# A change to a kernel

A Trainium2 kernel in raw Bass. Each change is traced through the code before it is run; then its result is given, and at the end why.

## The inputs

From the reference program:

~~~python
kernel_name = 'mk_decoder_postln_d1_seqx_r8_a140e9'
~~~

The reference program's inputs, by name, type and shape:

~~~text
x: float32 [32, 100, 128]
ctx_1024: float32 [32, 1444, 128]
L0_attn_W_r: float32 [128, 128]
L0_attn_b_r: float32 [128]
L0_attn_W_k: float32 [128, 128]
L0_attn_b_k: float32 [128]
L0_attn_W_v: float32 [128, 128]
L0_attn_b_v: float32 [128]
L0_attn_W_g: float32 [128, 128]
L0_attn_b_g: float32 [128]
L0_attn_W_o: float32 [128, 128]
L0_attn_b_o: float32 [128]
L0_attn_decay: float32 [16, 1, 1]
L0_attn_eta: float32 [16, 1, 1]
L0_attn_time_mix_r: float32 [1, 1, 128]
L0_attn_time_mix_k: float32 [1, 1, 128]
L0_attn_time_mix_v: float32 [1, 1, 128]
L0_attn_time_mix_g: float32 [1, 1, 128]
L0_attn_gn_weight: float32 [128]
L0_attn_gn_bias: float32 [128]
L0_xattn_Wq: float32 [128, 128]
L0_xattn_bq: float32 [128]
L0_xattn_Wk: float32 [128, 128]
L0_xattn_bk: float32 [128]
L0_xattn_Wv: float32 [128, 128]
L0_xattn_bv: float32 [128]
L0_xattn_Wo: float32 [128, 128]
L0_xattn_bo: float32 [128]
L0_ffn_gate_w: float32 [8, 128]
L0_ffn_gate_b: float32 [8]
L0_ffn_w1: float32 [8, 128, 128]
L0_ffn_b1: float32 [8, 128]
L0_ffn_w2: float32 [8, 128, 128]
L0_ffn_b2: float32 [8, 128]
L0_ffn_w3: float32 [8, 128, 128]
L0_ffn_b3: float32 [8, 128]
~~~

## The kernel

This version passes the check below. Parts that the changes do not touch are left out, as marked.

~~~python
from contextlib import ExitStack
import concourse.bass as bass
from concourse import mybir
F32 = mybir.dt.float32
BF16 = mybir.dt.bfloat16
I32 = mybir.dt.int32
U32 = mybir.dt.uint32
ALU = mybir.AluOpType
ACT = mybir.ActivationFunctionType
AX = mybir.AxisListType
RMAX = bass.bass_isa.ReduceOp.max
B, T, C = 32, 100, 128
H, D = 16, 8
S = 1444
E, TOPK = 8, 2
G = 4
NG = B // G
GT = G * T
Q4 = 4
NQ = H // Q4
KT = (S + 127) // 128
LAST = S - (KT - 1) * 128
PAIRS = H // 2
ARENA = 41900
SLOTS = 6
K_PART = (0, 0, 0, 1, 1, 2)
Q_PART = (0, 1, 2, 0, 1, 0)
ROWS = SLOTS * 16
UNITS = 2
UC = 4 * 2 * T
KC = (482, 482, 480)
NU = KT * UNITS
SS = 3
MAXN = (D ** 0.5) * 2.0
SCORE_BOUND = 64.0
STEPS = 5
CHORES = ((1, "k0"), (5, "k1"), (9, "k2"), (17, "bound"), (19, "sums"), (21, "attn"), (23, "out"))
SPREADS = ((11, "v0"), (12, "v1"), (13, "v2"))
NCH = len(CHORES)
CHORE = {name: i for i, (_, name) in enumerate(CHORES)}
def rows_of(t):
    return LAST if t == KT - 1 else 128
def build(nc, xT, xn, ctxT, Wrkvg, brkvg, mix, WoT, vec_c, bias_t, dec_in, eta_in,
          Wq, Wk, Wv, Wxo, gate_wT, gate_b, dec_all_in, headsel_in, w1, w2, w3, b12, b3, ident_in, iota_in, out):
    with ExitStack() as ctx:
        def sb(name, shape, dt=F32):
            return ctx.enter_context(nc.sbuf_tensor(name, shape, dt))
        def sem(name):
            return ctx.enter_context(nc.semaphore(name))
        v_d = nc.dram_tensor("v_d", (B, 128, KT * C), F32).ap()
        rkv_d = nc.dram_tensor("rkv_d", (B, T, 3 * C), F32).ap()
        wkv_d = nc.dram_tensor("wkv_d", (B, T, C), F32).ap()
        qparts_d = nc.dram_tensor("qparts_d", (3, C, B * T), BF16).ap()
        kparts_d = nc.dram_tensor("kparts_d", (2, 3, C, S), BF16).ap()
        ident = sb("ident", [128, 128])
        iota = sb("iota", [128, E])
        w_now = sb("w_now", [C, 4, C])
        w_prev = sb("w_prev", [C, 4, C])
        mix_s = sb("mix_s", [C, 4])
        mixc_s = sb("mixc_s", [C, 4])
        wo_s = sb("wo_s", [C, C])
        vecc = sb("vecc", [C, 4])
        bias_s = sb("bias_s", [T, 4, C])
        dec = sb("dec", [128, Q4])
        root_eta = sb("root_eta", [T, 2 * H])
        wq_s = sb("wq_s", [C, C])
        wk_s = sb("wk_s", [C, C])
        wv_s = sb("wv_s", [C, C])
        wxo_s = sb("wxo_s", [C, C])
        gw_s = sb("gw_s", [C, E])
        gb_s = sb("gb_s", [T, E])
        eps_s = sb("eps_s", [128, 1])
        x1 = sb("x1", [T, B + 1, C])
        dec_all = sb("dec_all", [1, 2, H])
        clip_test = sb("clip_test", [1, 4, H])
        flags = sb("flags", [1, 4], I32)
        headsel = sb("headsel", [C, H])
        qabs = sb("qabs", [C, B + 2])
        kabs = sb("kabs", [C, 2])
        kbound = sb("kbound", [C, 1])
        gate = sb("gate", [T, B, C])
        arena = sb("arena", [128, ARENA])
        def view(off, n, dt=F32, rows=128):
            v = arena[0:rows, off:off + n]
            if dt != F32:
                v = v.bitcast(dt)
            return v
        at = [0]
        def carve(n):
            o = at[0]
            at[0] += n
            assert at[0] <= ARENA, at[0]
            return o
        def per_batch(v):
            return v.rearrange("p (b n) -> p b n", b=G)
        rkv = view(carve((T + 1) * 96), (T + 1) * 96).rearrange("p (t n) -> p t n", n=96)
        over_wkv = at[0]
        wkv = view(carve((T + 1) * 32), (T + 1) * 32).rearrange("p (t n) -> p t n", n=32)
        state = [view(carve(256), 256) for _ in range(2)]
        decayed = view(carve(256), 256)
        prod = [view(carve(288), 288).rearrange("p (h i j) -> p h i j", h=4, i=D) for _ in range(2)]
        upd = view(carve(256), 256)
        rprod = view(carve(256), 256)
        small = view(carve(128), 128)
        stage2 = at[0]
        at[0] = over_wkv
        xg = [per_batch(view(carve(G * (T + 1)), G * (T + 1))) for _ in range(2)]
        gsig = per_batch(view(carve(G * C), G * C, rows=T))
        kv_sq = per_batch(view(carve(G * 2 * C), G * 2 * C, rows=T))
        nrm = per_batch(view(carve(G * 2 * H), G * 2 * H, rows=T))
        assert at[0] <= over_wkv + (T + 1) * 32
        at[0] = stage2
        kst0 = carve(PAIRS * S // 2)
        kres = view(carve(KC[0]), KC[0])
        kpart = view(carve(3 * S // 2), 3 * S // 2, dt=BF16).rearrange("p (s n) -> p s n", s=3)
        over_k = at[0]
        ctx_s = [view(carve(S), S) for _ in range(2)]
        qst = [view(carve(PAIRS * T), PAIRS * T, dt=BF16, rows=ROWS).rearrange(
            "p (h e t) -> p h e t", h=PAIRS, e=2) for _ in range(2)]
        vst = [view(carve(KT * 256), KT * 256).rearrange("p (k h n) -> p k h n", k=KT, h=PAIRS) for _ in range(2)]
        over_pexp = at[0]
        pexp = [view(carve(UC), UC) for _ in range(SS)]
        vbuf = [view(carve(KT * C), KT * C) for _ in range(2)]
        over_acc = at[0]
        acc_s = view(carve(4 * T), 4 * T)
        rden = view(carve(H), H, rows=T)
        attn = view(carve(C), C, rows=T).rearrange("p (h d) -> p h d", h=H)
        attnT = view(carve(T), T)
        at[0] = kst0
        rkv_nat = [per_batch(view(carve(G * 3 * C), G * 3 * C, rows=T)) for _ in range(2)]
        nat = [per_batch(view(carve(G * 512), G * 512, rows=T)) for _ in range(2)]
        assert at[0] <= over_k
        b_rkvg = view(over_pexp, 4 * C, rows=T)
        wrkvg = view(over_acc, 4 * C).rearrange("p (w n) -> p w n", w=4)
        at[0] = 0
        natw = [per_batch(view(carve(G * C), G * C, rows=T)) for _ in range(2)]
        xin = [per_batch(view(carve(G * C), G * C, rows=T)) for _ in range(2)]
        osum = [per_batch(view(carve(G * C), G * C, rows=T)) for _ in range(2)]
        attT = [view(carve(GT), GT) for _ in range(2)]
        x1T = [view(carve(GT), GT) for _ in range(2)]
        qpart = [view(carve(3 * GT // 2), 3 * GT // 2, dt=BF16).rearrange("p (s n) -> p s n", s=3) for _ in range(2)]
        qres = view(carve(GT), GT)
        bst = view(carve(64), 64)
        assert at[0] <= over_wkv
        at[0] = 0
        kst = [view(o, PAIRS * S // 2, dt=BF16, rows=ROWS).rearrange("p (h n) -> p h n", h=PAIRS)
               for o in (kst0, carve(PAIRS * S // 2))]
        dif = [view(carve(UC), UC) for _ in range(2)]
        rmax = view(carve(2 * UC), 2 * UC)
        amax = view(carve(2 * UC), 2 * UC)
        wexp = [view(carve(E * C), E * C).rearrange("p (e n) -> p e n", e=E) for _ in range(3)]
        b12_s = view(carve(2 * E), 2 * E).rearrange("p (l e) -> p l e", l=2)
        b3_s = view(carve(C), C, rows=E)
        assert at[0] <= stage2
        at[0] = stage2
        x2, fin, pr, cw = ([view(carve(G * k), G * k, rows=T).rearrange("p (b n) -> p b n", b=G) for _ in range(2)]
                           for k in (C, C, E, E))
        x2T, h1, h2 = ([view(carve(GT), GT) for _ in range(2)] for _ in range(3))
        cwT = [view(carve(GT), GT, rows=E) for _ in range(2)]
        lg, top, topf, oh = (view(carve(G * E), G * E, rows=T).rearrange("p (b e) -> p b e", b=G) for _ in range(4))
        topi = view(carve(G * 8), G * 8, rows=T, dt=U32).rearrange("p (b e) -> p b e", b=G)
        sm3 = view(carve(128), 128, rows=T)
        ps = ctx.enter_context(nc.psum_tensor("ps", [128, 8, 512], F32))
        wrkvg_in = sem("wrkvg_in")
        consts_in = sem("consts_in")
        experts_in = sem("experts_in")
        mixed_w = sem("mixed_w")
        xg_zero = sem("xg_zero")
        xg_in = [sem(f"xg_in{i}") for i in range(2)]
        proj_done = sem("proj_done")
        bias_done = sem("bias_done")
        sig_done = sem("sig_done")
        gated = sem("gated")
        kv_squared = sem("kv_squared")
        norm2_ready = sem("norm2_ready")
        norm_ready = sem("norm_ready")
        rkv_ready = sem("rkv_ready")
        rkv_out = [sem(f"rkv_out{i}") for i in range(2)]
        rkv_in = sem("rkv_in")
        chain = sem("chain")
# ... lines 181 to 217 left out
        rmax_ready = sem("rmax_ready")
        amax_ready = sem("amax_ready")
        scored = sem("scored")
        dif_ready = sem("dif_ready")
# ... lines 222 to 245 left out
        PRE, POST = 0, 64
        PRO = 8
# ... lines 248 to 253 left out
        NCONST = 19
        def passed(eng):
            eng.sem_inc(waits_passed, 1)
        def chained(eng, sm, base):
            n = [0]
            def link(ins):
                n[0] += 1
                ins.then_inc(sm, 1)
                eng.wait_ge(sm, base + n[0])
            return link, n
        N_STEP = 13
        @block.sync
        def _(sp):
            def load_x(g):
                sp.dma_start(xg[g % 2][:, :, 1:T + 1], xT[:, g * G:(g + 1) * G, :]).then_inc(xg_in[g % 2], 16)
            def load_ctx(b, u):
                sp.dma_start(ctx_s[u][:, :], ctxT[bass.ds(b, 1)].rearrange("o c n -> (o c) n")
                             ).then_inc(ctx_in[u], 16)
# ... lines 272 to 281 left out
            def redistribute(g):
                sp.wait_ge(rkv_out[g % 2], 16 * (g // 2) + 32)
                for q in range(NQ):
                    sp.dma_start(rkv[32 * q + g * G:32 * q + g * G + G, 0:T, :].rearrange("p t (w n) -> p t w n", w=3),
                                 rkv_d[g * G:(g + 1) * G].rearrange("b t (w q n) -> q b t w n", w=3, q=NQ)[q]
                                 ).then_inc(rkv_in, 16)
# ... lines 288 to 301 left out
            def store_k(b, u):
                o = 0
                for i, w in enumerate(KC):
                    sp.wait_ge(kpart_ready, b * 3 + i + 1)
                    passed(sp)
                    sp.dma_start(kparts_d[u, :, :, o:o + w].rearrange("s c n -> c s n"), kpart[:, :, o:o + w]
                                 ).then_inc(kpart_out[i], 16)
                    o += w
            def stack_k(b, u):
                for i in range(3):
                    sp.wait_ge(kpart_out[i], 16 * (b + 1))
                    passed(sp)
                for s in range(SLOTS):
                    sp.dma_start(kst[u][16 * s:16 * s + 16, :, :],
                                 kparts_d[u, K_PART[s]].rearrange("(h p) n -> p h n", p=16)).then_inc(kst_in[u], 16)
            def move_q(src, u):
                for s in range(SLOTS):
                    for e in range(2):
                        sp.dma_start(qst[u][16 * s + 8 * e:16 * s + 8 * e + 8, :, e, :],
                                     qparts_d[Q_PART[s], :, bass.ds(src * T, T)].rearrange(
                                         "(h e p) n -> e p h n", e=2, p=8)[e]).then_inc(kst_in[u], 16)
            def load_v(b, u):
                sp.dma_start(vbuf[u][:, :], v_d[bass.ds(b, 1)].rearrange("o p n -> (o p) n")).then_inc(v_in[u], 16)
            def v_moves(b, u, nxt):
                sp.wait_ge(v_posted, b + 1)
                passed(sp)
                load_ctx(nxt, u)
                sp.wait_ge(v_copied, b + 1 + 2)
                passed(sp)
                sp.dma_start(v_d[bass.ds(b, 1)].rearrange("o p n -> (o p) n"), vbuf[u][:, :]).then_inc(v_out[u], 16)
            sp.wait_ge(chore_posted, 3)
# ... lines 333 to 349 left out
            def load_group(g, u):
                sp.dma_start(natw[u][:, :, :], wkv_d[bass.ds(g * G, G)].rearrange("b t n -> t b n")
                             ).then_inc(natw_in[u], 16)
                sp.dma_start(xin[u][:, :, :], xn[bass.ds(g * G, G)].rearrange("b t n -> t b n")
                             ).then_inc(natw_in[u], 16)
            def store_q(g, u):
                sp.wait_ge(qpart_ready, g + 1)
                passed(sp)
                sp.dma_start(qparts_d[:, :, bass.ds(g * GT, GT)].rearrange("s c n -> c s n"),
                             qpart[u][:, :, :]).then_inc(q_out[u], 16)
# ... lines 360 to 363 left out
            def q_out_x_in(g, u):
                store_q(g, u)
                sp.wait_ge(x_added, g + 2)
                passed(sp)
                load_group(g + 3, 1 - u)
            with sp.Fori(0, NG // 2 - 2) as gg:
# ... lines 370 to 383 left out
            def around(b, u, next_ctx, next_v, last):
                if next_ctx is not None:
                    sp.wait_ge(chore_posted, PRO + NCH * b)
                    passed(sp)
                    load_ctx(next_ctx, 1 - u)
                if next_v is not None:
                    sp.wait_ge(v_spread, b + 1)
                    passed(sp)
                    load_v(next_v, u)
                if not last:
                    sp.wait_ge(scored, NU * b + 1)
                    passed(sp)
                    move_q(b + 1, 1 - u)
                    stack_k(b + 1, 1 - u)
# ... lines 398 to 407 left out
            with sp.Fori(0, NG // 2) as gg:
                for u in range(2):
                    g = gg * 2 + u
                    sp.wait_ge(out_ready, g + 1)
                    passed(sp)
                    sp.dma_start(out[bass.ds(g * G, G)].rearrange("b t n -> t b n"), fin[u][:, :, :]
                                 ).then_inc(out_stored[u], 16)
# ... lines 415 to 417 left out
        def _(pe):
            def project_k(u, i):
                o = sum(KC[:i])
                return nc.tensor.matmul(ps[:, 7, 0:KC[i]], wk_s[:], ctx_s[u][:, o:o + KC[i]], start=True, stop=True)
            def project_v(b, u):
                pe.wait_ge(ctx_in[u], 8 * (b - u) + 16)
                pe.wait_ge(v_copied, b + 1)
                for t in range(KT):
                    m = rows_of(t)
                    last = nc.tensor.matmul(ps[0:m, 3 * u + t // 4, t % 4 * C:(t % 4 + 1) * C],
                                            ctx_s[u][:, t * 128:t * 128 + m], wv_s[:], start=True, stop=True)
                last.then_inc(v_posted, 1)
# ... lines 430 to 456 left out
            def output_projection(g, u):
                pe.wait_ge(natw_in[u], 16 * (g - u) + 32)
                for b in range(G):
                    last = nc.tensor.transpose(ps[:, u, b * T:(b + 1) * T], natw[u][:, b, :], ident[0:T, 0:T])
                last.then_inc(wkvT_posted, 1)
                pe.wait_ge(attT_ready, g + 1)
                for b in range(G):
                    last = nc.tensor.matmul(ps[0:T, 2 + u, b * C:(b + 1) * C], attT[u][:, b * T:(b + 1) * T], wo_s[:],
                                            start=True, stop=True)
                last.then_inc(o_posted, 1)
            def q_projection(g, u):
                pe.wait_ge(x1_ready, g + 1)
                for b in range(G):
                    last = nc.tensor.transpose(ps[:, 4 + u, b * T:(b + 1) * T], osum[u][:, b, :], ident[0:T, 0:T])
                last.then_inc(x1T_posted, 1)
                pe.wait_ge(x1T_ready, g + 1)
                nc.tensor.matmul(ps[:, 6 + u, 0:GT], wq_s[:], x1T[u][:, :], start=True, stop=True).then_inc(q_posted, 1)
# ... lines 474 to 481 left out
            def bound():
                return nc.tensor.matmul(ps[0:1, 7, 0:H], kbound[:], headsel[:], start=True, stop=True)
            def sums():
                for s in range(2):
                    for e in range(2):
                        last = nc.tensor.transpose(ps[0:T, 7, s * 256 + e * 112:s * 256 + e * 112 + 128],
                                                   acc_s[:, s * 200 + e * 100:s * 200 + e * 100 + 100], ident[:])
                return last
            def scores(u, n):
                t, slot = n // 2, n % SS
                m = rows_of(t)
                for j in range(4):
                    last = nc.tensor.matmul(ps[0:m, 2 * slot + j // 2, j % 2 * 200:j % 2 * 200 + 200],
                                            kst[u][:, n % 2 * 4 + j, t * 128:t * 128 + m],
                                            qst[u][:, n % 2 * 4 + j, :, :], start=True, stop=True)
                return last
            def pv(u, n, slot, t):
                m, un = rows_of(t), n % 2
                for j in range(4):
                    last = nc.tensor.matmul(ps[32 * j:32 * j + 32, 6, un * 200:un * 200 + 200],
                                            vst[u][0:m, t, un * 4 + j, :],
                                            pexp[slot][0:m, j * 200:j * 200 + 200],
                                            start=(n == 0), stop=(n >= NU - 2), skip_group_check=True)
                return last
            def pv_unit(b, u, n):
                if n == 0:
                    pe.wait_ge(acc_copied, b + 1)
                pe.wait_ge(exp_done, NU * (b + 1) + n + 1)
                if n >= NU - 2:
                    passed(pe)
                pv(u, n, n % SS, n // 2).then_inc(pv_done, 1)
            def chore(b, u, name):
# ... lines 514 to 529 left out
            def attention(b, u):
                pe.wait_ge(flag_ready, b + 1)
                passed(pe)
                flag = pe.value_load(flags[0:1, 1 + u:2 + u], min_val=0, max_val=1)
                pe.wait_ge(kst_in[u], (8 * (b - u) + 16) * 3 * SLOTS)
# ... lines 535 to 591 left out
            def transposed(g, u):
                pe.wait_ge(x2_ready, g + 1)
                for b in range(G):
                    last = nc.tensor.transpose(ps[:, 0, b * T:(b + 1) * T], x2[u][:, b, :], ident[0:T, 0:T])
                last.then_inc(x2T_posted, 1)
            def logits(g, u):
                pe.wait_ge(x2T_ready, g + 1)
                for b in range(G):
                    last = nc.tensor.matmul(ps[0:T, 1, b * E:(b + 1) * E], x2T[u][:, b * T:(b + 1) * T], gw_s[:],
                                            start=True, stop=True)
                last.then_inc(logits_posted, 1)
            def weighted_bias(g, u, part):
# ... lines 604 to 608 left out
                else:
                    pe.wait_ge(cwT_ready, g + 1)
                    passed(pe)
                    for b in range(G):
                        last = nc.tensor.matmul(ps[0:T, 1, b * C:(b + 1) * C], cwT[u][:, b * T:(b + 1) * T],
                                                b3_s[:, :], start=True, stop=True)
                    last.then_inc(base_posted, 1)
            def layer1(g, u, e):
                pe.wait_ge(h1_ready, g * E + e - 1 + 2)
                nc.tensor.matmul(ps[:, 2 + e % 2, 0:GT], wexp[0][:, e, :], x2T[u][:, :], start=True,
                                 stop=True).then_inc(h1_posted, 1)
            def layer2(g, u, e):
                pe.wait_ge(h1_ready, g * E + e + 1 + 2)
                nc.tensor.matmul(ps[:, 4 + e % 2, 0:GT], wexp[1][:, e, :], h1[e % 2][:, :], start=True,
                                 stop=True).then_inc(h2_posted, 1)
            def layer3(g, u, e):
                pe.wait_ge(h2_ready, g * E + e + 1)
                pe.wait_ge(h3_used, g * E + e - 1 + 2)
                for b in range(G):
                    last = nc.tensor.matmul(ps[0:T, 6 + e % 2, b * C:(b + 1) * C], h2[e % 2][:, b * T:(b + 1) * T],
                                            wexp[2][:, e, :], start=True, stop=True)
                last.then_inc(h3_posted, 1)
# ... lines 631 to 653 left out
        def _(act):
# ... lines 655 to 671 left out
            def copy_v(b, u, part):
                if part == 0:
                    act.wait_ge(v_posted, b + 1)
                    act.wait_ge(v_out[u], 8 * (b - u) + 16)
                if part < 2:
                    nc.scalar.activation(vbuf[u][:, 512 * part:512 * part + 512], ps[:, 3 * u + part, :], ACT.Copy)
                else:
                    nc.scalar.activation(vbuf[u][:, 1024:1408], ps[:, 3 * u + 2, 0:384], ACT.Copy)
                    nc.scalar.activation(vbuf[u][0:LAST, 1408:1536], ps[0:LAST, 3 * u + 2, 384:512], ACT.Copy
                                         ).then_inc(v_copied, 1)
# ... lines 682 to 693 left out
            with act.Else():
                def minus_v(t, u):
                    nc.scalar.activation(prod[u][:, :, :, D], rkv[:, bass.ds(t, 1), 64:96].rearrange(
                        "p o (h d) -> p (o h) d", d=D), ACT.Copy, scale=-1.0).then_inc(act_recur, 1)
                act.wait_ge(recur, 1)
                minus_v(0, 0)
                def decay(t, u):
                    act.wait_ge(recur, t * STEPS + 1)
                    for h in range(Q4):
                        last = nc.scalar.activation(decayed[:, 64 * h:64 * h + 64],
                                                    state[u][:, 64 * h:64 * h + 64], ACT.Copy,
                                                    scale=dec[:, h:h + 1])
                    last.then_inc(act_recur, 1)
                    minus_v(t + 1, 1 - u)
                assert 3 * B <= T and T % 2 == 0
                with act.Fori(0, B // 2) as i:
                    for k in range(6):
                        decay(6 * i + k, k % 2)
                        copy_v(2 * i + k // 3, k // 3, k % 3)
                for t in range(3 * B, T):
                    decay(t, t % 2)
            act.wait_ge(var_ready, 1)
            nc.scalar.activation(small[:, 80:84], small[:, 64:72].rearrange("p (h n) -> p h n", n=2)[:, :, 1],
                                 ACT.Sqrt, bias=eps_s[:]).then_inc(std_ready, 1)
            def scaled_wkv(g, u):
                act.wait_ge(wkvT_posted, g + 1)
                nc.scalar.activation(attT[u][:, :], ps[:, u, 0:GT], ACT.Identity, scale=vecc[:, 0:1],
                                     bias=vecc[:, 1:2]).then_inc(attT_ready, 1)
            def x1_and_q(g, u):
                act.wait_ge(var_ready, g + 2)
                nc.scalar.activation(bst[0:T, 40:44], bst[0:T, 32:40].rearrange("p (h n) -> p h n", n=2)[:, :, 1],
                                     ACT.Sqrt, bias=eps_s[0:T]).then_inc(std_ready, 1)
                act.wait_ge(x1T_posted, g + 1)
                nc.scalar.activation(x1T[u][:, :], ps[:, 4 + u, 0:GT], ACT.Copy).then_inc(x1T_ready, 1)
                act.wait_ge(q_posted, g + 1)
                act.wait_ge(q_out[u], 8 * (g - u) + 16)
                nc.scalar.activation(qpart[u][:, 0, :], ps[:, 6 + u, 0:GT], ACT.Identity, bias=vecc[:, 2:3]
                                     ).then_inc(q_high, 1)
            scaled_wkv(0, 0)
            with act.Fori(0, NG // 2 - 1) as gg:
                for u in range(2):
                    scaled_wkv(gg * 2 + u + 1, 1 - u)
                    x1_and_q(gg * 2 + u, u)
            scaled_wkv(NG - 1, 1)
            x1_and_q(NG - 2, 0)
            x1_and_q(NG - 1, 1)
            def exps(b, u):
                act.wait_ge(flag_ready, b + 1)
                passed(act)
                flag = act.value_load(flags[0:1, 1 + u:2 + u], min_val=0, max_val=1)
                with act.If(flag):
                    for n in range(NU):
                        m = rows_of(n // 2)
                        act.wait_ge(dif_ready, NU * b + n + 1)
                        act.wait_ge(pv_done, NU * b + n + 1)
                        nc.scalar.activation(pexp[n % SS][0:m, :], dif[n % 2][0:m, :], ACT.Exp,
                                             scale=float(D) ** -0.5).then_inc(exp_done, 1)
                with act.Else():
                    for n in range(NU):
                        m = rows_of(n // 2)
                        act.wait_ge(pv_done, NU * b + n + 1)
                        act.wait_ge(scored, NU * b + n + 1)
                        nc.scalar.activation(pexp[n % SS][0:m, :].rearrange("p (a n) -> p a n", a=2),
                                             ps[0:m, 2 * (n % SS):2 * (n % SS) + 2, 0:400], ACT.Exp,
                                             scale=float(D) ** -0.5).then_inc(exp_done, 1)
            with act.Fori(0, B // 2) as i:
                exps(2 * i, 0)
                exps(2 * i + 1, 1)
            def std(o):
                nc.scalar.activation(sm3[:, o + 40:o + 44],
                                     sm3[:, o + 32:o + 40].rearrange("p (h n) -> p h n", n=2)[:, :, 1],
                                     ACT.Sqrt, bias=eps_s[0:T]).then_inc(std3, 1)
            def gate_exps(g, u):
                act.wait_ge(logits_ready, g + 1)
                nc.scalar.activation(pr[u][:, :, :], lg[:, :, :], ACT.Exp).then_inc(gate_exp, 1)
            def relus(g, u, first, last):
                for e in range(E + 1):
                    if e < E:
                        act.wait_ge(h1_posted, g * E + e + 1)
                        nc.scalar.activation(h1[e % 2][:, :], ps[:, 2 + e % 2, 0:GT], ACT.Relu,
                                             bias=b12_s[:, 0, e:e + 1]).then_inc(h1_ready, 1)
                    if e >= 1:
                        act.wait_ge(h2_posted, g * E + e)
                        act.wait_ge(h3_posted, g * E + e - 2 + 2)
                        nc.scalar.activation(h2[(e - 1) % 2][:, :], ps[:, 4 + (e - 1) % 2, 0:GT], ACT.Relu,
                                             bias=b12_s[:, 1, e - 1:e]).then_inc(h2_ready, 1)
                    if e == 2 and not first:
                        act.wait_ge(var3, 2 * g + 1)
                        std(POST)
                    if e == 3 and not last:
                        act.wait_ge(var3, 2 * g + 2)
                        std(PRE)
                if not last:
                    gate_exps(g + 1, 1 - u)
            act.wait_ge(var3, 1)
            std(PRE)
            gate_exps(0, 0)
            relus(0, 0, True, False)
            with act.Fori(0, NG // 2 - 1) as gg:
                relus(gg * 2 + 1, 1, False, False)
                relus(gg * 2 + 2, 0, False, False)
            relus(NG - 1, 1, False, True)
            act.wait_ge(var3, 2 * NG)
            std(POST)
        @block.gpsimd
        def _(pool):
            for u in range(2):
                last = nc.gpsimd.memset(vbuf[u][:, (KT - 1) * C:KT * C], 0.0)
            last.then_inc(vbuf_set, 1)
            n = 0
            for u in range(2):
                nc.gpsimd.memset(qst[u][:, :, :, :], 0.0).then_inc(pool_set, 1)
                nc.gpsimd.memset(vst[u][:, :, :, :], 0.0).then_inc(pool_set, 1)
                n += 2
                pool.wait_ge(pool_set, n)
                for e in range(2):
                    nc.gpsimd.memset(vst[u][:, :, :, 16 * e + D:16 * e + D + 1], 1.0).then_inc(pool_set, 1)
                    n += 1
            for i in (1, 2):
                nc.gpsimd.memset(pexp[i][:, :], 1.0).then_inc(pool_set, 1)
                n += 1
            pool.wait_ge(pool_set, n)
            pool.sem_inc(stage2_set, 1)
            pool.wait_ge(clip_flag, 1)
            may_clip = pool.value_load(flags[0:1, 0:1], min_val=0, max_val=1)
            with pool.If(may_clip):
                pool.sem_inc(rprod_ready, 1)
            with pool.Else():
                with pool.Fori(0, T // 2) as i:
                    for u in range(2):
                        t = 2 * i + u
                        pool.wait_ge(recur, (t + 1) * STEPS + 1)
                        nc.gpsimd.tensor_tensor(
                            rprod.rearrange("p (h i j) -> p h i j", h=4, i=D),
                            state[1 - u].rearrange("p (h i j) -> p h i j", h=4, i=D),
                            rkv[:, bass.ds(t, 1), 0:32].rearrange("p o (h d) -> p (o h) d", d=D).unsqueeze(
                                2).broadcast_to([128, 4, D, D]), ALU.mult).then_inc(rprod_ready, 1)
            def maxima(b, u):
                pool.wait_ge(flag_ready, b + 1)
                passed(pool)
                flag = pool.value_load(flags[0:1, 1 + u:2 + u], min_val=0, max_val=1)
                with pool.If(flag):
                    pool.wait_ge(rmax_ready, b + 1)
                    passed(pool)
                    nc.gpsimd.partition_all_reduce(amax[:, :], rmax[:, :], 128, RMAX).then_inc(amax_ready, 1)
                with pool.Else():
                    pool.sem_inc(amax_ready, 1)
            with pool.Fori(0, B // 2) as i:
                maxima(2 * i, 0)
                maxima(2 * i + 1, 1)
        @block.vector
        def _(dve):
            V = nc.vector
            for freed in (proj_done, bias_done, bias_done, gated, v_copied, v_copied):
                dve.sem_inc(freed, 1)
            for stored in (*rkv_out, *v_out, *q_out, *out_stored):
                dve.sem_inc(stored, 16)
            for freed in (pv_done, amax_ready, rprod_ready):
                dve.sem_inc(freed, 1)
            dve.sem_inc(exp_done, NU)
            link, n = chained(dve, chain, 0)
            for u in range(2):
                link(V.memset(xg[u][:, :, 0:1], 0.0))
            dve.sem_inc(xg_zero, 1)
            link(V.memset(eps_s[:], 1e-5))
            link(V.memset(rkv[:, T:T + 1, :], 0.0))
            link(V.memset(rprod[:, :], 0.0))
            link(V.memset(x1[:, 0, :], 0.0))
            link(V.memset(qabs[:, B:B + 2], 0.0))
            link(V.memset(state[0][:, :], 0.0))
            dve.wait_ge(wrkvg_in, 16 * 2)
            link(V.tensor_scalar(mixc_s[:], mix_s[:], -1.0, 1.0, ALU.mult, ALU.add))
            V.tensor_tensor(w_now[:, :, :], wrkvg[:, :, :], mix_s[:].unsqueeze(2).broadcast_to([C, 4, C]),
                            ALU.mult).then_inc(mixed_w, 1)
            V.tensor_tensor(w_prev[:, :, :], wrkvg[:, :, :], mixc_s[:].unsqueeze(2).broadcast_to([C, 4, C]),
                            ALU.mult).then_inc(mixed_w, 1)
            dve.wait_ge(consts_in, 16 * 16)
            n_pre = n[0]
            n_a = 3
            def add_bias(g, u):
                dve.wait_ge(proj_done, g + 2)
                V.tensor_tensor(nat[u][:, :, :], ps[0:T, 4 * u:4 * u + 4, :],
                                b_rkvg.unsqueeze(1).broadcast_to([T, G, 512]), ALU.add).then_inc(bias_done, 1)
            def finish(g, u):
                link, n = chained(dve, chain, g * n_a + n_pre)
                kv8 = nat[u][:, :, C:3 * C].rearrange("p b (h d) -> p b h d", d=D)
                dve.wait_ge(kv_squared, g + 1)
                V.tensor_reduce(nrm[:, :, :], kv_sq[:, :, :].rearrange("p b (h d) -> p b h d", d=D), AX.X,
                                ALU.add).then_inc(norm2_ready, 1)
                dve.wait_ge(sig_done, 2 * g + 5)
                V.tensor_tensor(gate[:, bass.ds(g * G, G), :], nat[u][:, :, 3 * C:4 * C], gsig[:, :, :],
                                ALU.mult).then_inc(gated, 1)
                dve.wait_ge(norm_ready, g + 1)
                link(V.tensor_scalar_max(nrm[:, :, :], nrm[:, :, :], 1e-12))
                link(V.reciprocal(nrm[:, :, :], nrm[:, :, :]))
                link(V.tensor_tensor(nrm[:, :, :], nrm[:, :, :],
                                     root_eta[:].unsqueeze(1).broadcast_to([T, G, 2 * H]), ALU.mult))
                dve.wait_ge(rkv_out[u], 8 * (g - u) + 16)
                V.tensor_tensor(rkv_nat[u][:, :, C:3 * C].rearrange("p b (h d) -> p b h d", d=D), kv8, nrm[:, :, :].unsqueeze(3).broadcast_to([T, G, 2 * H, D]),
                                ALU.mult).then_inc(rkv_ready, 1)
                dve.wait_ge(rkv_ready, g + 1)
                assert n[0] == n_a
            add_bias(0, 0)
            with dve.Fori(0, NG // 2 - 1) as gg:
                for u in range(2):
                    g = gg * 2 + u
                    add_bias(g + 1, 1 - u)
                    finish(g, u)
            add_bias(NG - 1, 1)
            finish(NG - 2, 0)
            finish(NG - 1, 1)
            link, n = chained(dve, chain, NG * n_a + n_pre)
            dve.wait_ge(clip_sig, 1)
            hd, he = dec_all[:, 0, :], dec_all[:, 1, :]
            link(V.scalar_tensor_tensor(clip_test[:, 0, :], hd, 2.0, he, ALU.mult, ALU.subtract))
            link(V.tensor_tensor(clip_test[:, 1, :], hd, hd, ALU.mult))
            link(V.tensor_scalar(clip_test[:, 2, :], clip_test[:, 1, :], -1.0, 1.0, ALU.mult, ALU.add))
            link(V.tensor_tensor(clip_test[:, 2, :], clip_test[:, 2, :], clip_test[:, 0, :], ALU.mult))
            link(V.tensor_tensor(clip_test[:, 1, :], clip_test[:, 1, :], he, ALU.mult))
            link(V.scalar_tensor_tensor(clip_test[:, 3, :], clip_test[:, 2, :], 28.0, clip_test[:, 1, :], ALU.mult,
                                        ALU.subtract))
            link(V.tensor_reduce(clip_test[:, 0, 0:1], clip_test[:, 3, :], AX.X, ALU.min))
            V.tensor_scalar(flags[0:1, 0:1], clip_test[:, 0, 0:1], 0.0, None, ALU.is_lt).then_inc(clip_flag, 1)
            n_pre += NG * n_a + n[0]
            n_k, n_bound, n_sums = 2, 1, 2
            def take_k(b, i, posted, base):
                link, n = chained(dve, chain, base)
                o, w = sum(KC[:i]), KC[i]
                first = isinstance(b, int) and b == 0
                if i or not first:
                    dve.wait_ge(kpart_ready, 3 * b + i)
                p = ps[:, 7, 0:w]
                hi, mid, lo = (kpart[:, j, o:o + w] for j in range(3))
                if not first:
                    dve.wait_ge(kpart_out[i], 16 * b)
                dve.wait_ge(chore_posted, posted)
                link(V.tensor_scalar(hi, p, vecc[:, 3:4], None, ALU.add))
                V.scalar_tensor_tensor(kres[:, 0:w], p, vecc[:, 3:4], hi, ALU.add, ALU.subtract
                                       ).then_inc(chore_taken, 1)
                dve.wait_ge(chore_taken, posted)
                link(V.tensor_copy(mid, kres[:, 0:w]))
                V.tensor_tensor(lo, kres[:, 0:w], mid, ALU.subtract).then_inc(kpart_ready, 1)
                assert n[0] == n_k
            def k_max(u, base):
                V.tensor_reduce(kabs[:, u:u + 1], kpart[:, 0, :], AX.X, ALU.max, apply_absolute_value=True
                                ).then_inc(chain, 1)
                dve.wait_ge(chain, base + 3 * n_k + 1)
            def bound_scores(b, u):
                V.tensor_tensor(kbound[:], kabs[:, u:u + 1], qabs[:, bass.ds(b, 1)], ALU.mult
                                ).then_inc(kbound_ready, 1)
            def spread_v(b, u, i):
                dve.wait_ge(v_in[u], 8 * (b - u) + 16)
                if not isinstance(b, int):
                    dve.wait_ge(pv_done, NU * (b - 1) + 4)
                dst = vst[u].rearrange("p k h (e n) -> p (k h e) n", e=2)
                src = vbuf[u][:, :].rearrange("p (k n) -> p k n", n=D)
                if i < 2:
                    V.tensor_copy(dst[:, 64 * i:64 * i + 64, 0:D], src[:, 64 * i:64 * i + 64, :])
                else:
                    V.tensor_copy(dst[:, 128:176, 0:D], src[:, 128:176, :])
                    V.tensor_copy(dst[0:LAST, 176:192, 0:D], src[0:LAST, 176:192, :]).then_inc(v_spread, 1)
            for i in range(3):
                take_k(0, i, i + 1, n_pre + n_k * i)
            k_max(0, n_pre)
            n_pre += 3 * n_k + 1
            dve.wait_ge(rkv_in, 16 * NQ * NG)
            def vec_of(tile, t, o):
                return tile[:, bass.ds(t, 1), o:o + 32].rearrange("p o (h d) -> p (o h) d", d=D)
            def over_i(v):
                return v.unsqueeze(2).broadcast_to([128, 4, D, D])
            def over_j(v):
                return v.unsqueeze(3).broadcast_to([128, 4, D, D])
            def head(v):
                return v.unsqueeze(2).broadcast_to([128, 4, D * D])
            st4 = [x.rearrange("p (h i j) -> p h i j", h=4, i=D) for x in state]
            sth = state[0].rearrange("p (h n) -> p h n", h=4)
            up4 = upd.rearrange("p (h i j) -> p h i j", h=4, i=D)
            pred = small[:, 16:48].rearrange("p (h i) -> p h i", h=4)
            dve.sem_inc(recur, 1)
            dve.wait_ge(clip_flag, 1)
            may_clip = dve.value_load(flags[0:1, 0:1], min_val=0, max_val=1)
            with dve.If(may_clip):
                pr4 = prod[0][:, :, :, 0:D]
                with dve.Fori(0, T) as t:
                    link, n = chained(dve, recur, t * N_STEP + 1)
                    link(V.tensor_tensor(pr4, st4[0], over_i(vec_of(rkv, t, 32)), ALU.mult))
                    link(V.tensor_reduce(pred, pr4, AX.X, ALU.add))
                    link(V.tensor_tensor(pred, pred, vec_of(rkv, t, 64), ALU.subtract))
                    link(V.tensor_tensor(sth, sth, head(dec[:]), ALU.mult))
                    link(V.tensor_tensor(up4, over_j(pred), over_i(vec_of(rkv, t, 32)), ALU.mult))
                    link(V.tensor_tensor(state[0][:, :], state[0][:, :], upd[:, :], ALU.subtract))
                    link(V.tensor_tensor(upd[:, :], state[0][:, :], state[0][:, :], ALU.mult))
                    link(V.tensor_reduce(small[:, 4:8], upd.rearrange("p (h n) -> p h n", h=4), AX.X, ALU.add))
                    dve.sem_inc(step_ss, 1)
                    dve.wait_ge(step_n, t + 1)
                    link(V.tensor_scalar_max(small[:, 12:16], small[:, 8:12], 1.0))
                    link(V.reciprocal(small[:, 0:4], small[:, 12:16]))
                    link(V.tensor_tensor(sth, sth, head(small[:, 0:4]), ALU.mult))
                    link(V.tensor_tensor(pr4, st4[0], over_i(vec_of(rkv, t, 0)), ALU.mult))
                    link(V.tensor_reduce(vec_of(wkv, t + 1, 0), pr4, AX.X, ALU.add))
                    assert n[0] == N_STEP, n
            with dve.Else():
                def read_out(t):
                    return V.tensor_reduce(vec_of(wkv, t, 0), rprod.rearrange("p (h i j) -> p h i j", h=4, i=D),
                                           AX.X, ALU.add).then_inc(recur, 1)
                with dve.Fori(0, T // 2) as i:
                    for u in range(2):
                        t = 2 * i + u
                        at_step = t * STEPS + 1
                        dve.wait_ge(recur, at_step)
                        V.tensor_tensor(prod[u][:, :, :, 0:D], st4[u], over_i(vec_of(rkv, t, 32)),
                                        ALU.mult).then_inc(recur, 1)
                        dve.wait_ge(act_recur, 2 * t + 1)
                        dve.wait_ge(recur, at_step + 1)
                        V.tensor_reduce(pred, prod[u][:, :, :, :], AX.X, ALU.add).then_inc(recur, 1)
                        dve.wait_ge(recur, at_step + 2)
                        V.tensor_tensor(up4, over_j(pred), over_i(vec_of(rkv, t, 32)), ALU.mult).then_inc(recur, 1)
                        dve.wait_ge(rprod_ready, t + 1)
                        read_out(t)
                        dve.wait_ge(act_recur, 2 * t + 2)
                        dve.wait_ge(recur, at_step + 3)
                        V.tensor_tensor(state[1 - u][:, :], decayed[:, :], upd[:, :], ALU.subtract).then_inc(recur, 1)
                dve.wait_ge(rprod_ready, T + 1)
                read_out(T)
                dve.wait_ge(recur, T * STEPS + 2)
            link, n = chained(dve, chain, n_pre)
            bns = upd[:, 0:48].rearrange("p (h c n) -> p h c n", h=4, c=2)
            for h in range(4):
                for c in range(2):
                    last = V.bn_stats(bns[:, h, c, :], wkv[:, 50 * c + 1:50 * c + 51, 8 * h:8 * h + 8])
            link(last)
            for h in range(4):
                last = V.bn_aggr(small[:, 64 + 2 * h:66 + 2 * h], bns[:, h, :, :].rearrange("p c n -> p (c n)"))
                if h < 3:
                    link(last)
            last.then_inc(var_ready, 1)
            dve.wait_ge(std_ready, 1)
            link(V.reciprocal(small[:, 84:88], small[:, 80:84]))
            for h in range(4):
                w = wkv[:, 1:T + 1, 8 * h:8 * h + 8]
                last = V.tensor_scalar(w, w, small[:, 64 + 2 * h:65 + 2 * h], small[:, 84 + h:85 + h],
                                       ALU.subtract, ALU.mult)
            last.then_inc(wkv_ready, 1)
            n_norm = n[0]
            base_c = n_pre + n_norm
            for i in range(3):
                take_k(1, i, 4 + i, base_c + n_k * i)
            k_max(1, base_c)
            base_c += 3 * n_k + 1
            dve.wait_ge(stage2_set, 1)
            for i in range(3):
                spread_v(0, 0, i)
            n_mix, n_split = 4, 3
            def mix_in(link, g, u):
                dve.wait_ge(o_posted, g + 1)
                link(V.tensor_tensor(osum[u][:, :, :], per_batch(ps[0:T, 2 + u, :]),
                                     bias_s[:, 0, :].unsqueeze(1).broadcast_to([T, G, C]), ALU.add))
                link(V.tensor_tensor(osum[u][:, :, :], osum[u][:, :, :], gate[:, bass.ds(g * G, G), :], ALU.mult))
                V.tensor_tensor(osum[u][:, :, :], osum[u][:, :, :], xin[u][:, :, :], ALU.add).then_inc(x_added, 1)
                dve.wait_ge(x_added, g + 1)
                for b in range(G):
                    last = V.bn_stats(bst[0:T, 6 * b:6 * b + 6], osum[u][:, b, :])
                link(last)
                passed(dve)
                for b in range(G):
                    last = V.bn_aggr(bst[0:T, 32 + 2 * b:34 + 2 * b], bst[0:T, 6 * b:6 * b + 6])
                last.then_inc(var_ready, 1)
            def split_q(link, g, u):
                dve.wait_ge(q_high, g + 1)
                link(V.scalar_tensor_tensor(qres[:, :], ps[:, 6 + u, 0:GT], vecc[:, 2:3], qpart[u][:, 0, :], ALU.add,
                                            ALU.subtract))
                link(V.tensor_copy(qpart[u][:, 1, :], qres[:, :]))
                V.tensor_tensor(qpart[u][:, 2, :], qres[:, :], qpart[u][:, 1, :], ALU.subtract
                                ).then_inc(qpart_ready, 1)
                dve.wait_ge(qpart_ready, g + 1)
                link(V.tensor_reduce(qabs[:, bass.ds(g * G, G)], qpart[u][:, 0, :].rearrange("p (b t) -> p b t", b=G),
                                     AX.X, ALU.max, apply_absolute_value=True))
            def normalise_x1(link, g, u):
                dve.wait_ge(std_ready, g + 2)
                link(V.reciprocal(bst[0:T, 44:48], bst[0:T, 40:44]))
                for b in range(G):
                    last = V.tensor_scalar(osum[u][:, b, :], osum[u][:, b, :], bst[0:T, 32 + 2 * b:33 + 2 * b],
                                           bst[0:T, 44 + b:45 + b], ALU.subtract, ALU.mult)
                last.then_inc(x1_ready, 1)
                dve.wait_ge(x1_ready, g + 1)
                V.tensor_tensor(x1[:, bass.ds(g * G + 1, G), :], osum[u][:, :, :],
                                bias_s[:, 2, :].unsqueeze(1).broadcast_to([T, G, C]), ALU.add)
            def x1_group(g, u, base, split):
                link, n = chained(dve, chain, base)
                mix_in(link, g, u)
                if split:
                    split_q(link, g - 1, 1 - u)
                normalise_x1(link, g, u)
                assert n[0] == n_mix + split * n_split, n
# ... lines 1088 to 1098 left out
            def take_bound(b, u, posted, base):
                dve.wait_ge(chore_posted, posted)
                V.tensor_reduce(clip_test[0:1, 0, 0:1], ps[0:1, 7, 0:H], AX.X, ALU.max).then_inc(chain, 1)
                dve.wait_ge(chain, base + 1)
                if not isinstance(b, int):
                    dve.wait_ge(amax_ready, b)
                V.tensor_scalar(flags[0:1, 1 + u:2 + u], clip_test[0:1, 0, 0:1], SCORE_BOUND * float(D) ** 0.5,
                                None, ALU.is_gt).then_inc(flag_ready, 1)
                dve.wait_ge(flag_ready, b + 1)
                dve.sem_inc(chore_taken, 1)
            def copy_sums(b):
                dve.wait_ge(pv_done, NU * b + 3)
                V.tensor_copy(acc_s[:, :], ps[:, 6, 0:4 * T]).then_inc(acc_copied, 1)
            def take_sums(posted, base):
                link, n = chained(dve, chain, base)
                dve.wait_ge(chore_posted, posted)
                v = ps[0:T, 7, :].rearrange("p (h n) -> p h n", n=32)
                link(V.reciprocal(rden[:, :], v[:, :, D]))
                link(V.tensor_tensor(attn[:, :, :], v[:, :, 0:D], rden[:, :].unsqueeze(2).broadcast_to([T, H, D]),
                                     ALU.mult))
                assert n[0] == n_sums
                V.tensor_tensor(attn[:, :, :], attn[:, :, :], bias_s[:, 1, :].rearrange("p (h d) -> p h d", d=D),
                                ALU.add).then_inc(chore_taken, 1)
            def take_attn(posted):
                dve.wait_ge(chore_posted, posted)
                V.tensor_copy(attnT[:, :], ps[:, 7, 0:T]).then_inc(chore_taken, 1)
            def take_out(b, posted):
                dve.wait_ge(chore_posted, posted)
                xb = x1[:, bass.ds(b, 1), :].rearrange("p o n -> p (o n)")
                V.tensor_tensor(xb, ps[0:T, 7, 0:C], xb, ALU.add).then_inc(chore_taken, 1)
# ... lines 1129 to 1147 left out
            def attention(b, u, base):
                copy_sums(b)
                dve.wait_ge(flag_ready, b + 1)
                passed(dve)
                flag = dve.value_load(flags[0:1, 1 + u:2 + u], min_val=0, max_val=1)
                with dve.If(flag):
# ... lines 1154 to 1164 left out
                    dve.sem_inc(rmax_ready, 1)
                    dve.wait_ge(amax_ready, b + 2)
                    for n in range(NU):
                        un, m = n % 2, rows_of(n // 2)
# ... lines 1169 to 1196 left out
            def stats(link, src, o):
                for b in range(G):
                    last = V.bn_stats(sm3[:, o + 6 * b:o + 6 * b + 6], src(b))
                link(last)
                passed(dve)
                for b in range(G):
                    last = V.bn_aggr(sm3[:, o + 32 + 2 * b:o + 34 + 2 * b], sm3[:, o + 6 * b:o + 6 * b + 6])
                last.then_inc(var3, 1)
            def normalise(link, src, dst, o, done):
                dve.wait_ge(std3, done)
                link(V.reciprocal(sm3[:, o + 48:o + 52], sm3[:, o + 40:o + 44]))
                for b in range(G):
                    last = V.tensor_scalar(dst[:, b, :], src(b), sm3[:, o + 32 + 2 * b:o + 33 + 2 * b],
                                           sm3[:, o + 48 + b:o + 49 + b], ALU.subtract, ALU.mult)
                return last
            def wide(v, n):
                return v.unsqueeze(2).broadcast_to([T, G, n])
            def prepare(link, g, u, part, done):
                def src(b):
                    return x1[:, bass.ds(g * G + 1 + b, 1), :].rearrange("p o n -> p (o n)")
# ... lines 1217 to 1230 left out
                elif part == 4:
                    dve.wait_ge(gate_exp, g + 1)
                    link(V.tensor_reduce(sm3[:, 52:56], pr[u][:, :, :], AX.X, ALU.add))
                    link(V.reciprocal(sm3[:, 56:60], sm3[:, 52:56]))
                    link(V.tensor_tensor(pr[u][:, :, :], pr[u][:, :, :], wide(sm3[:, 56:60], E), ALU.mult))
                    passed(dve)
                    for b in range(G):
                        last = V.max(top[:, b, :], pr[u][:, b, :])
                    link(last)
                    passed(dve)
                    for b in range(G):
                        last = V.max_index(topi[:, b, :], top[:, b, :], pr[u][:, b, :])
# ... lines 1243 to 1249 left out
                    for k, dst in enumerate((cw[u], oh)):
                        last = V.tensor_tensor(dst[:, :, :], dst[:, :, :], pr[u][:, :, k:k + 1].broadcast_to(
                            [T, G, E]), ALU.mult)
                    link(last)
                    V.tensor_tensor(cw[u][:, :, :], cw[u][:, :, :], oh[:, :, :], ALU.add).then_inc(cw_ready, 1)
# ... lines 1255 to 1263 left out
            def write_out(link, g, u, done):
                dve.wait_ge(out_stored[u], 8 * (g - u) + 16)
                normalise(link, lambda b: x2[u][:, b, :], fin[u], POST, done).then_inc(out_ready, 1)
            OWN = {1: 5, 3: 6}
            NEXT = {0: 0, 2: 1, 4: 2, 5: 3, 7: 4}
            def group(g, u, base, first, last_one):
                link, n = chained(dve, ch3, base)
                dve.wait_ge(cw_ready, g + 1)
                for e in range(E):
# ... lines 1273 to 1275 left out
                    for b in range(G):
                        last = V.scalar_tensor_tensor(x2[u][:, b, :], ps[0:T, 6 + e % 2, b * C:(b + 1) * C],
                                                      cw[u][:, b, e:e + 1], x2[u][:, b, :], ALU.mult, ALU.add)
                    last.then_inc(h3_used, 1)
                    if e in OWN:
# ... lines 1281 to 1311 left out
def kernel(**inputs):
# ... lines 1313 to 1316 left out
    A, X, F = "L0_attn_", "L0_xattn_", "L0_ffn_"
    def wide(v, n):
        return np.ascontiguousarray(np.broadcast_to(v, (n,) + v.shape))
# ... lines 1320 to 1322 left out
    arrays = {
# ... lines 1324 to 1333 left out
        "eta_in": wide(np.tile(a[A + "eta"].reshape(H), 2), T),
# ... lines 1335 to 1346 left out
    args = [nc.dram_tensor(n + "_dram", v.shape, mybir.dt.from_np(v.dtype), kind="ExternalInput").ap()
            for n, v in arrays.items()]
    args.append(nc.dram_tensor("out_dram", (B, T, C), F32, kind="ExternalOutput").ap())
# ... lines 1350 to 1353 left out
~~~

## The check

Each version is built for the chip and then run in the instruction-level simulator with its race detector on. The run must end, and the outputs must be finite and agree with the reference within bounds. A version can fail by a data race, a semaphore race, a deadlock, NaN or inf, wrong values, a read of memory that it has not written, or a refusal by the build. The simulator fills memory that was never written with NaN and refuses most reads of bytes that still belong to an earlier tile.

## Change 1, to the kernel above

~~~diff
--- before.py
+++ after.py
@@ -32,7 +32,7 @@
 NU = KT * UNITS
 SS = 3
 MAXN = (D ** 0.5) * 2.0
-SCORE_BOUND = 64.0
+SCORE_BOUND = 30.0
 STEPS = 5
 CHORES = ((1, "k0"), (5, "k1"), (9, "k2"), (17, "bound"), (19, "sums"), (21, "attn"), (23, "out"))
 SPREADS = ((11, "v0"), (12, "v1"), (13, "v2"))
@@ -910,7 +910,7 @@
             link(V.tensor_scalar(clip_test[:, 2, :], clip_test[:, 1, :], -1.0, 1.0, ALU.mult, ALU.add))
             link(V.tensor_tensor(clip_test[:, 2, :], clip_test[:, 2, :], clip_test[:, 0, :], ALU.mult))
             link(V.tensor_tensor(clip_test[:, 1, :], clip_test[:, 1, :], he, ALU.mult))
-            link(V.scalar_tensor_tensor(clip_test[:, 3, :], clip_test[:, 2, :], 28.0, clip_test[:, 1, :], ALU.mult,
+            link(V.scalar_tensor_tensor(clip_test[:, 3, :], clip_test[:, 2, :], 1e-9, clip_test[:, 1, :], ALU.mult,
                                         ALU.subtract))
             link(V.tensor_reduce(clip_test[:, 0, 0:1], clip_test[:, 3, :], AX.X, ALU.min))
             V.tensor_scalar(flags[0:1, 0:1], clip_test[:, 0, 0:1], 0.0, None, ALU.is_lt).then_inc(clip_flag, 1)
~~~

### Trace

1. Diff, in order.
 - Hunk 1: `SCORE_BOUND` goes 64.0 to 30.0. It is read in `take_bound`, which writes `flags[0:1, 1 + u:2 + u]`. That flag selects the branch in `exps`, `maxima`, and both `attention` bodies.
 - Hunk 2: the factor 28.0 becomes 1e-9 in the `scalar_tensor_tensor` that writes `clip_test[:, 3, :]`. This feeds `flags[0:1, 0:1]`, the branch of the recurrence on DVE, ACT and Pool. No shape, bank, semaphore or offset is altered.

2. What does hunk 2 compute? With d = `hd` and e = `he`, row 3 = 1e-9·(1−d²)(2d−e) − d²·e. For ordinary positive d and e, say 0.9 and 0.1, this is about 3e-10 − 0.081, negative. The minimum is below 0, so `ALU.is_lt` gives 1 and `may_clip` is set. The operand is still an fp32 immediate, 1e-9 is a normal number, and the seven links and `clip_flag` are unchanged.

3. Does the clipping branch compute the same recurrence? Per step: pred = S·k, minus v, decay S, up = pred⊗k, S − up. The Else branch folds −v in by `minus_v` as a ninth column and takes `decayed` − `upd`, the same sums. The clip branch also squares the state, reduces it, takes max(norm, 1), a reciprocal and scales. A norm under the limit gives a factor of 1. So the branch is the general one, and taking it more often changes rounding only.

4. Link count in the clip branch: eight links before `dve.sem_inc(step_ss, 1)`, five after, 13 = `N_STEP`. At t=0 the base is 1, supplied by `dve.sem_inc(recur, 1)`; values run 2 to 14. At t=50 the base is 651; at t=99 it is 1288, ending at 1301. Each link waits for its own completion, so `step_ss` rises only once `small[:, 4:8]` has landed. `small[:, 8:12]` is read after `step_n` ≥ t+1. The matching ACT lines are left out (`act.If(may_clip)`), so their form is not judged.

5. Could another engine race with this branch? Pool takes its If and does only `pool.sem_inc(rprod_ready, 1)`; no DVE wait on it remains in the clip branch. `rprod` is untouched by Pool. ACT's `decay` and `minus_v` sit in Else, so `decayed` and `prod` are not touched by them. `recur` is waited on by ACT and Pool only in Else. After the loop every DVE write is behind a link, so reusing `upd` for `bns` is ordered.

6. Is `wkv` fully written? The clip branch writes `vec_of(wkv, t + 1, 0)`, columns 1 to 100. `bn_stats` reads 50c+1 to 50c+50 and the normalisation reads 1:T+1. Column 0 has no reader in the printed lines.

7. V copies for PE: in Else ACT interleaves `copy_v` over 96 steps. The clip branch must supply 32 batches of `v_copied` too; those lines are left out.

8. Hunk 1: the threshold goes from 64·√8 = 181.0 to 84.9, so some batches may now set the flag. For those batches exp takes `dif` (score minus maximum), which leaves the softmax ratio the same. Both branches are therefore valid for any score size.

9. Do counts agree in the If branch? Pool waits `rmax_ready` ≥ b+1, then raises `amax_ready`, as its Else does. The DVE waits `amax_ready` ≥ b+2, and one was pre-added, so b=0 needs Pool's first, b=31 its 32nd. `exps` waits `dif_ready` ≥ 24b+n+1 and `pv_done` ≥ 24b+n+1, that is pv of unit n−3 finished. `pexp[n % 3]` was last read by unit n−3, so it is free. The counts of `rmax_ready` and `dif_ready` in the DVE's Else, and the max computation, are left out.

10. Space used by that branch: `kst[1]` 5776, then `dif` 1600, `rmax` 1600, `amax` 1600, `wexp` 3072, then 16 and 128, ending at 13792 below `stage2` at 14912. The pieces are disjoint. They overlie `rkv`, `wkv` and stage-2 buffers whose use likely ends before attention.

11. Flag write against readers: `take_bound` waits `amax_ready` ≥ b before overwriting `flags[1+u]`, last read for b−2. Pool's raise for b−2 gives b with the pre-added one, so its read closed. ACT and PE signal their reads through later increments and left-out lines; the threshold value alters none of this.

12. Weighing: both constants steer toward the safe general paths. The riskiest new access is ACT's write of `small[:, 8:12]` read by `tensor_scalar_max`, closed by `dve.wait_ge(step_n, t + 1)`. The remaining doubt lies in left-out halves of branches that may be newly exercised. The forecast is a pass.

Verdict before the run: it passes the check (chance of passing: 85 in 100).

### Result

The version failed with a semaphore race.

~~~text
SemaphoreRace: DVE (I-5803) waits for semaphore $165 amax_ready >= 21, which can be met by Pool (I-4402) (incremented it to 21) and also by Pool (I-4383) (incremented it to 22): on hardware the wait may pass after either.
~~~

## Trying a fix

With one count pre-added, Pool raises `amax_ready` to b+2 for batch b: 21 (I-4402) belongs to batch 19, 22 (I-4383) to batch 20. With `SCORE_BOUND` at 30.0, batch 19 likely takes `partition_all_reduce`, which increments only on completion, and batch 20 likely takes `pool.sem_inc`, which the sequencer runs without waiting for that completion. `PRO = 8` suggests that flags are computed two batches ahead, so `flag_ready` need not hold batch 20 back. Its increment can come first and satisfy the DVE's `>= 21` while `amax` is still being written; `take_bound` also waits on this count. The If branch must keep Pool from its next increment until the reduction has completed. A wait there covers both DVE waits; 30.0 and 1e-9 can stay.

~~~diff
--- before.py
+++ after.py
@@ -837,4 +837,6 @@
                     passed(pool)
                     nc.gpsimd.partition_all_reduce(amax[:, :], rmax[:, :], 128, RMAX).then_inc(amax_ready, 1)
+                    pool.wait_ge(amax_ready, b + 2)
+                    passed(pool)
                 with pool.Else():
                     pool.sem_inc(amax_ready, 1)
~~~

Batch 0 ends at 1 + 1 = 2 and batch 19 at 21, so the wait for b + 2 counts exactly the increment just issued. Every later increment is Pool's own and follows the wait, so 22 can no longer precede 21. No deadlock follows, because the reduction needs nothing issued after it. The remaining risk is a second fault in the left-out halves of the attention branches when flagged and unflagged batches alternate. A pass is likely. Chance of passing: 84 in 100.

The patched version passed the check.

The pass confirms that Pool's wait after the reduce orders its `amax_ready` increments with both constants kept; the patched version was not run on a chip. It cures the fault. It gives up only Pool's freedom to load the next flag while a reduce runs. No printed line gives the flags, but the message and the printed waits imply that batch 19 is flagged and batch 20 is not: two sequencer increments would be in order, and a reduce for batch 20 would first wait for `rmax_ready`. That flags are computed two batches ahead rests on `PRO = 8` and on left-out lines. The printed code shows no other place to mend.

## Why change 1 failed

The message applies this rule: a wait for at least a count must not be satisfiable by an increment that is ordered neither after the wait nor after the increments it counts. The Trainium skill's PSUM page supports the mechanism: a sequencer instruction waits only for dispatch, so its increment can precede an engine instruction's completion.

Before the change, the bound of 64 likely left every flag clear, so all of Pool's raises were sequencer increments in order.

Harm on a chip comes if the `b + 2` wait passes early. The `b + 2` wait would let an unfinished `amax` be read, whereas at `take_bound` Pool has already loaded batch 19's flag.

The trace in hindsight. Step 9 went wrong. It counted totals, "b=0 needs Pool's first, b=31 its 32nd", and assumed that the increments land in batch order. The sums are right, but it never asked whether the reduce's completion is ordered before the next batch's `pool.sem_inc(amax_ready, 1)`. The printed `maxima` showed two kinds of increment on one semaphore with no wait after the reduce.

Step 11 repeated the assumption: "Pool's raise for b−2 gives b" is arithmetic, not proof of which increment arrived. Its conclusion that Pool's flag read is closed still holds, because Pool loads each flag before it issues that batch's or a later raise.

Step 8 saw that some batches may now set the flag, yet considered only softmax values. Its claim that both branches are "valid for any score size" is also false: the Else branch of `exps` takes the exponential of the scaled scores without subtracting a maximum, so large scores would overflow fp32, and `SCORE_BOUND` is there to keep them out of it. Lowering the bound does not expose that.

Step 12's claim that both constants steer toward "safe general paths" was unsupported, and its riskiest access, `small[:, 8:12]`, was in the wrong place.

To carry over. When a changed threshold lets runtime branches mix, check every semaphore raised by an engine completion in one branch and by `sem_inc` in the other. Matching totals do not show that successive increments are ordered.
